# A change to a kernel

A Trainium2 kernel in Tile for eight cores. Each change is traced through the code before it is run; then its result is given, and at the end why.

## The inputs

From the reference program:

~~~python
kernel_name = 'mk_flamingo_gated_d1_seqx_r4_fad4f6'
~~~

The reference program's inputs, by name, type and shape, before any split over the cores:

~~~text
x: bfloat16 [8, 512, 256]
ctx_1024: bfloat16 [8, 512, 256]
g_xattn: bfloat16 [1]
g_ffn: bfloat16 [1]
L0_ffn_wq: bfloat16 [256, 256]
L0_ffn_wk: bfloat16 [256, 256]
L0_ffn_wv: bfloat16 [256, 256]
L0_ffn_wo: bfloat16 [256, 256]
L0_ffn_w_router: bfloat16 [256, 8]
L0_ffn_wg: bfloat16 [8, 256, 704]
L0_ffn_wu: bfloat16 [8, 256, 704]
L0_ffn_wd: bfloat16 [8, 704, 256]
L0_ffn_g1: bfloat16 [256]
L0_ffn_g2: bfloat16 [256]
~~~

## The kernel

This version passes the check below. Lines that stand in the diff are not repeated here, as marked.

~~~python
import numpy as np
import ml_dtypes
import concourse.bass as bass
from concourse import mybir
from concourse import dve_ops
F = mybir.ActivationFunctionType
A = mybir.AluOpType
AX = mybir.AxisListType
BF = mybir.dt.bfloat16
F32 = mybir.dt.float32
F16 = mybir.dt.float16
U32 = mybir.dt.uint32
I32 = mybir.dt.int32
ET = mybir.EngineType
C8 = ("core_a", "core_b", "hbm")
PSUM = bass.MemoryType.PSUM
BIG = 3.0e38
LO, HI = 1.0e-32, 1.0e33
HS = (0, 2, 1, 3, 4, 6)
WHY = "counts and offsets of 512 picks over 8 experts: 1..256 and 0..512 by construction"
def input_shard_spec():
    return {"x": (C8, None, None), "ctx_1024": (C8, None, None)}
def _consts():
    p = np.arange(128)
    ident = np.eye(128, dtype=np.float32)
    U = (p[:, None] < p[None, :]).astype(np.float32)
    ones = np.ones((128, 128), np.float32)
    inv = 1.0 / 10000.0 ** (np.arange(0, 16, 2, dtype=np.float32) / 16)
    t = np.arange(512, dtype=np.float32)
    fr = np.einsum("i,j->ij", t, inv).astype(np.float32)
    cos, sin = np.cos(fr), np.sin(fr)
    c16 = np.concatenate([cos, cos], -1).reshape(4, 128, 16).transpose(1, 0, 2).reshape(128, 64)
    s16 = np.concatenate([-sin, sin], -1).reshape(4, 128, 16).transpose(1, 0, 2).reshape(128, 64)
    cb = np.concatenate([U, ones, c16, s16], 1).astype(ml_dtypes.bfloat16)
    i8 = np.tile(np.arange(8, dtype=np.float32), (128, 1))
    mincnt = np.tile(np.repeat(np.array([1.0, 0.0], np.float32), 8), (128, 1))
    cf = np.concatenate([i8, mincnt], 1).astype(np.float32)
    i512 = np.tile(np.arange(512, dtype=np.float16), (128, 1))
    return ident.astype(ml_dtypes.bfloat16), cb, cf, i512
def bcast(ap, dims):
    return bass.AP(ap.tensor, ap.offset, [ap.ap[0]] + list(dims))
def kernel(tc, ins, outs):
    nc = tc.nc
    V, S, T, G, SY = nc.vector, nc.scalar, nc.tensor, nc.gpsimd, nc.sync
    out = outs[0]
    idn, cbn, cfn, ion = _consts()
    idd = nc.inline_tensor(idn, name="idd")
    cbd = nc.inline_tensor(cbn, name="cbd")
    cfd = nc.inline_tensor(cfn, name="cfd")
    iod = nc.inline_tensor(ion, name="iod")
    with tc.sbuf_pool(name="sb", bufs=1) as sb, \
            tc.sbuf_pool(name="wk", bufs=2) as wk, \
            tc.sbuf_pool(name="w1", bufs=1) as w1, \
            tc.sbuf_pool(name="pp", bufs=3) as pp, \
# ... lines 55 to 61 stand in the diff
        cp, xn, qp, kp = (big[:, i] for i in range(4))
        ident_t = sb.tile([128, 128], BF, name="ident_t")
        cf = sb.tile([128, 24], F32, name="cf")
        cb = sb.tile([128, 384], BF, name="cb")
        iota = sb.tile([128, 512], F16, name="iota")
        gx = sb.tile([128, 2], BF, name="gx")
        xs = ins["x"][0].rearrange("(t p) d -> p t d", p=128)
        cs_ = ins["ctx_1024"][0].rearrange("(t p) d -> p t d", p=128)
        SY.dma_start(out=x_sb[:, 0:1], in_=xs[:, 0:1])
        S.dma_start(out=c_sb[:, 0:2], in_=cs_[:, 0:2])
        SY.dma_start(out=c_sb[:, 2:4], in_=cs_[:, 2:4])
        S.dma_start(out=ident_t[:], in_=idd[:])
        SY.dma_start(out=x_sb[:, 1:4], in_=xs[:, 1:4])
        ident = ident_t[:]
        warm = sb.tile([128, 1], F32, name="warm")
        mh = sb.tile([128, 1], F32, name="mh")
        V.memset(warm[:], 0.0)
        S.activation(warm[:], warm[:], F.Exp)
        G.memset(mh[:], -0.5)
        def rsqrt(o, v):
            G.tensor_tensor(o, v, bcast(mh[:], [(0, v.free_size())]), A.pow)
        def flat(a):
            return a.rearrange("p t h c -> p (t h) c")
        qzs = [sb.tile([128, 4, 4, 128], BF, name=f"qz{i}") for i in range(3)]
        def qz_zero(i):
            G.memset(qzs[i][:].rearrange("p a b c -> p (a b c)").bitcast(F32), 0.0)
        S.dma_start(out=gx[:, 0:1], in_=bass.AP(ins["g_xattn"], 0, [[0, 128], [1, 1]]))
        S.dma_start(out=gx[:, 1:2], in_=bass.AP(ins["g_ffn"], 0, [[0, 128], [1, 1]]))
        tg = sb.tile([128, 2], F32, name="tg")
        S.activation(tg[:], gx[:], F.Tanh)
        va1 = sb.tile([128, 4, 16, 17], BF, name="va1")
        va2 = sb.tile([128, 4, 16, 17], BF, name="va2")
        SY.dma_start(out=cb[:], in_=cbd[:])
        SY.dma_start(out=cf[:], in_=cfd[:])
        SY.dma_start(out=iota[:], in_=iod[:])
        Umat, ones = cb[:, 0:128], cb[:, 128:256]
        cosv = cb[:, 256:320].rearrange("p (t f) -> p t f", t=4)
        sinv = cb[:, 320:384].rearrange("p (t f) -> p t f", t=4)
        iota8, mincnt = cf[:, 0:8], cf[:, 8:24]
        g12b = sb.tile([128, 2, 2], BF, name="g12b")
        SY.dma_start(out=g12b[:, 0, :], in_=ins["L0_ffn_g1"].rearrange("(k p) -> p k", p=128))
        SY.dma_start(out=g12b[:, 1, :], in_=ins["L0_ffn_g2"].rearrange("(k p) -> p k", p=128))
        g2b = sb.tile([128, 256], BF, name="g2b")
        SY.dma_start(out=g2b[:], in_=bass.AP(ins["L0_ffn_g2"], 0, [[0, 128], [1, 256]]))
        wqkv = sb.tile([128, 2, 768], BF, name="wqkv")
        for i, n in enumerate(("wq", "wk", "wv")):
            SY.dma_start(out=wqkv[:, :, i * 256:(i + 1) * 256], in_=ins["L0_ffn_" + n].rearrange("(k p) n -> p k n", p=128))
        wo = sb.tile([128, 2, 256], BF, name="wo")
        SY.dma_start(out=wo[:], in_=ins["L0_ffn_wo"].rearrange("(k p) n -> p k n", p=128))
        wr = sb.tile([128, 2, 8], BF, name="wr")
        SY.dma_start(out=wr[:], in_=ins["L0_ffn_w_router"].rearrange("(k p) n -> p k n", p=128))
        wg = sb.tile([128, 8, 2, 768], BF, name="wg")
        wu = sb.tile([128, 8, 2, 768], BF, name="wu")
        wd = sb.tile([128, 8, 6, 256], BF, name="wd")
        for e0 in range(0, 8, 4):
            es = slice(e0, e0 + 4)
            SY.dma_start(out=wg[:, es, :, 0:704], in_=ins["L0_ffn_wg"][es].rearrange("e (k p) h -> p e k h", p=128))
            SY.dma_start(out=wu[:, es, :, 0:704], in_=ins["L0_ffn_wu"][es].rearrange("e (k p) h -> p e k h", p=128))
            for e in range(e0, e0 + 4):
                SY.dma_start(out=wd[:, e, 0:5, :], in_=ins["L0_ffn_wd"][e, 0:640].rearrange("(i p) d -> p i d", p=128))
            SY.dma_start(out=wd[0:64, es, 5, :], in_=ins["L0_ffn_wd"][es, 640:704].rearrange("e p d -> p e d"))
        kT = sb.tile([128, 4, 512], BF, name="kT")
        kT2 = sb.tile([128, 4, 512], BF, name="kT2")
        st0 = sb.tile([128, 4, 6], F32, name="st0")
        mv0 = sb.tile([128, 4, 2], F32, name="mv0")
        ve0 = sb.tile([128, 4], F32, name="ve0")
        rs0 = sb.tile([128, 4], F32, name="rs0")
        def ev(E, d, src):
            (S.copy if E is S else V.tensor_copy)(d, src)
        def pad_g(src, dst, g, E):
            ps = psm.tile([128, 4, 128], BF, name="tp", tag="m")
            for t in range(4):
                T.transpose(ps[:, t, :], src[:, t, g * 4:(g + 1) * 4, :].rearrange("p a b -> p (a b)"), ident)
            ev(E, dst[:, g, :], ps[:].rearrange("p t c -> p (t c)"))
        def pad_t(src, dst, t, E, g0=0, g1=4):
            ps = psm.tile([128, 4, 128], BF, name="tp", tag="m")
            for g in range(g0, g1):
                T.transpose(ps[:, g, :], src[:, t, g * 4:(g + 1) * 4, :].rearrange("p a b -> p (a b)"), ident)
            ev(E, dst[:, g0:g1, t * 128:(t + 1) * 128], ps[:, g0:g1])
        def pad_q(src, ph, g0=0, g1=4):
            dst = qzs[ph % 3]
            t = ph % 4
            ps = psm.tile([128, 4, 128], BF, name="tp", tag="m")
            for g in range(g0, g1):
                T.transpose(ps[:, g, :], src[:, t, g * 4:(g + 1) * 4, :].rearrange("p a b -> p (a b)"), ident)
            for j in range(4):
                r = slice(32 * j, 32 * j + 32)
                V.tensor_copy(dst[r, g0:g1, j, :], ps[r, g0:g1])
        def ln0(t):
            V.bn_stats(st0[:, t, :], x_sb[:, t, :])
            V.bn_aggr(mv0[:, t, :], st0[:, t, :])
            V.tensor_scalar(ve0[:, t:t + 1], mv0[:, t, 1:2], 1e-5, None, A.add)
            rsqrt(rs0[:, t:t + 1], ve0[:, t:t + 1])
            V.tensor_scalar(xn[:, t, :, 0:16], x_sb[:, t, :].rearrange("p (h d) -> p h d", d=16), mv0[:, t, 0:1], rs0[:, t:t + 1], A.subtract, A.mult)
        def heads(a):
            return a.rearrange("p (h d) -> p h d", d=16)
        pool_start = tc.manual_schedule(engines={ET.Pool, ET.DVE, ET.PE})
        pool_start.__enter__()
        G.memset(xn[:, 0, :, 16:32], 0.0)
        qz_zero(0)
        V.memset(flat(cp)[:, :, 16:32], 0.0)
        V.memset(flat(cp)[:, :, 16:19], 1.0)
        for t in (2, 3):
            S.copy(cp[:, t, :, 0:16], heads(c_sb[:, t, :]))
        V.bn_stats(st0[:, 0, :], x_sb[:, 0, :])
        V.bn_aggr(mv0[:, 0, :], st0[:, 0, :])
        V.tensor_scalar(ve0[:, 0:1], mv0[:, 0, 1:2], 1e-5, None, A.add)
        rsqrt(rs0[:, 0:1], ve0[:, 0:1])
        for t in (0, 1):
            V.tensor_copy(cp[:, t, :, 0:16], heads(c_sb[:, t, :]))
        pad_g(cp, kT, 0, S)
        pad_g(cp, kT, 1, S)
        V.tensor_scalar(xn[:, 0, :, 0:16], heads(x_sb[:, 0, :]), mv0[:, 0, 0:1], rs0[:, 0:1], A.subtract, A.mult)
        pad_q(xn, 0, 0, 1)
        V.memset(flat(xn)[:, 16:64, 16:32], 0.0)
        G.memset(va1[:, :, :, 16:17], 1.0)
        for t in range(4):
            G.tensor_copy(va1[:, t, :, 0:16], heads(c_sb[:, t, :]))
        g12 = sb.tile([128, 2, 2], F32, name="g12")
        tgh = sb.tile([128, 1], F32, name="tgh")
# ... lines 182 to 187 stand in the diff
            for t in range(1, 4):
                V.bn_stats(st0[:, t, :], x_sb[:, t, :])
                V.bn_aggr(mv0[:, t, :], st0[:, t, :])
            V.tensor_scalar(ve0[:, 1:4], mv0[:, 1:4, 1], 1e-5, None, A.add)
            rsqrt(rs0[:, 1:4], ve0[:, 1:4])
            for t in range(1, 4):
                V.tensor_scalar(xn[:, t, :, 0:16], heads(x_sb[:, t, :]), mv0[:, t, 0:1], rs0[:, t:t + 1], A.subtract, A.mult)
            qz_zero(2)
            G.tensor_copy(g12[:], g12b[:])
            for k in range(2):
                G.tensor_scalar(wqkv[:, k, :], wqkv[:, k, :], g12[:, 0, k:k + 1], None, A.mult)
                G.tensor_scalar(wr[:, k, :], wr[:, k, :], g12[:, 1, k:k + 1], None, A.mult)
            G.memset(flat(qp)[:, :, 16:32], 0.0)
            G.memset(flat(kp)[:, :, 16:32], 0.0)
            G.memset(flat(kp)[:, :, 16:19], 1.0)
            G.memset(flat(qp)[:, :, 16:17], -200.0)
# ... lines 204 to 209 stand in the diff
                for c, v in ((16, 1), (17, 512), (18, 2), (19, 0)):
                    G.memset(cnts[i][:, c:c + 1], v)
            G.memset(wg[:, :, :, 704:768], 0.0)
            G.memset(wu[:, :, :, 704:768], 0.0)
            G.memset(wd[64:128, :, 5, :], 0.0)
        x1 = sb.tile([128, 4, 256], F32, name="x1")
        x2 = sb.tile([128, 4, 256], F32, name="x2")
        base = sb.tile([128, 4, 256], F32, name="base")
        l1 = sb.tile([128, 4, 16], F32, name="l1")
        l2 = sb.tile([128, 4, 16], F32, name="l2")
        hr = sb.tile([128, 4, 256], BF, name="hr")
        mine = sb.tile([128, 4, 256], BF, name="mine")
        hhs, sss, mxs, mis = [], [], [], []
        for hf in range(2):
            hhs.append(sb.tile([128, 2, 256], F32, name=f"hh{hf}"))
            sss.append(sb.tile([128, 2], F32, name=f"ss{hf}"))
            mxs.append(sb.tile([128, 2, 8], F32, name=f"mx{hf}"))
            mis.append(sb.tile([128, 2, 8], U32, name=f"mi{hf}"))
        def steps(ph, kTs, va, oh):
            causal, t = divmod(ph, 4)
            nb = t + 1 if causal else 4
            qz = qzs[ph % 3]
            units = [(g, kt) for g in range(4) for kt in range(nb)]
            n_mm = 16 * nb
            cnt = [0]
            res = []
            for i in range(0, len(units), 2):
                box = {}
                def st(i=i, box=box):
                    ps = pss.tile([128, 2, 512], F32, name="s", tag="s")
                    box["s"] = ps
                    for u in range(2):
                        g, kt = units[i + u]
                        T.matmul(ps[:, u, :], kTs[:, g, kt * 128:(kt + 1) * 128], qz[:, g].rearrange("p j q -> p (j q)"), start=True, stop=True)
                def ex(i=i, box=box):
                    P = pp.tile([128, 2, 512], BF, name="P", tag="P")
                    box["p"] = P
                    S.activation(P[:], box["s"][:], F.Exp, scale=0.25)
                    for u in range(2):
                        if causal and units[i + u][1] == t:
                            v = bcast(P[:, u, 0:1], [(128, 4), (1, 128)])
                            G.affine_select(v, v, [[0, 4], [1, 128]], A.is_ge, 0.0, base=0, channel_multiplier=-1)
                def pv(i=i, box=box):
                    if "o" not in oh:
                        oh["o"] = pso.tile([128, 512], F32, name="o", tag="o")[:, 0:272].rearrange("p (h c) -> p h c", c=17)
                    o = oh["o"]
                    for u in range(2):
                        g, kt = units[i + u]
                        for j in range(4):
                            h = 4 * g + j
                            cnt[0] += 1
                            T.matmul(o[:, h, :], box["p"][:, u, j * 128:(j + 1) * 128], va[:, kt, h, :],
                                     start=cnt[0] == 1, stop=cnt[0] == n_mm)
# ... lines 263 to 273 stand in the diff
            vv = wk.tile([128, 2], F32, name="vv")
            rr = wk.tile([128, 2], F32, name="rr")
            V.bn_stats(st[:], x1[:, t, :])
            V.bn_aggr(mv[:], st[:])
# ... lines 278 to 329 stand in the diff
            aoT = wk.tile([128, 2, 128], BF, name="aoT")
            ev(E, aoT[:], tp[:])
            yield
# ... lines 333 to 361 stand in the diff
            V.tensor_scalar(ms[:], ss[:], 1.0 / 256, 1e-6, A.mult, A.add)
            r2 = wk.tile([128, 2], F32, name="r2")
            rsqrt(r2[:], ms[:])
            ix = wk.tile([128, 2, 2], F32, name="ix")
            V.tensor_copy(ix[:], mi[:, :, 0:2])
            cm = wk.tile([128, 2, 2, 2, 8], F32, name="cm")
            ixb = bcast(ix[:], [(2, 2), (1, 2), (0, 8)])
            i8b = bcast(iota8, [(0, 2), (0, 2), (1, 8)])
            V.tensor_tensor(cm[:, 0], i8b, ixb, A.is_equal)
            V.tensor_tensor(cm[:, 1], i8b, ixb, A.is_gt)
            mm = wk.tile([128, 2, 2, 8], BF, name="mm")
            V.tensor_tensor(mm[:], cm[:, :, :, 0, :], cm[:, :, :, 1, :], A.add)
            yield
            rp = psm.tile([128, 2, 2, 8], F32, name="rp", tag="m")
            T.matmul(rp[:, 1].rearrange("p a b -> p (a b)"), ones, mm[:, :, 0, :], start=True, stop=False)
            T.matmul(rp[:, 1].rearrange("p a b -> p (a b)"), ones, mm[:, :, 1, :], start=False, stop=True)
            for t in range(2):
                T.matmul(rp[:, 0, t, :], Umat, mm[:, 0, t, :], start=True, stop=False)
                T.matmul(rp[:, 0, t, :], ones, mm[:, 1, 0, :], start=False, stop=False)
# ... lines 381 to 435 stand in the diff
                G.tensor_scalar(base[:, tt, :], hhs[hf][:, t, :], tg[:, 1:2], None, A.mult)
                G.tensor_tensor(base[:, tt, :], base[:, tt, :], x1[:, tt, :], A.add)
        def hidden(hf):
            xe, eoT, cnt = xes[hf], eoTs[hf], cnts[hf]
            vals = {}
            for en, m0 in ((ET.PE, 0), (ET.DVE, 0), (ET.Activation, 0), (ET.Pool, 8)):
                _, v = nc.values_load_multi_w_load_instructions(cnt[0:1, m0:20], engines=[en], min_val=0, max_val=512,
                                                                skip_runtime_bounds_check_because=WHY)
                vals[en] = [None] * m0 + list(v)
            rP, rA, rD, rE = [], [], [], []
            for e in range(8):
                v = vals[ET.PE]
                r = T.shape_register(hf * 8 + e)
                T.move_shape([r], [[(v[16], v[e])]])
                rP.append(r)
                v = vals[ET.DVE]
                r = V.shape_register(hf * 8 + e)
                V.move_shape([r], [[(v[16], v[e]), (v[17], v[18])]])
                rD.append(r)
                r = V.shape_register(16 + hf * 8 + e)
                V.move_shape([r], [[(v[16], v[e])]])
                rE.append(r)
                v = vals[ET.Activation]
                r = S.shape_register(hf * 8 + e)
                S.move_shape([r], [[(v[16], v[e]), (v[17], v[18])]])
                rA.append(r)
            def xcopy(e):
                xE = xep.tile([128, 2, 256], BF, name="xE")
                if e == 0:
                    V.tensor_copy(xE[:], xe[:, :, bass.ds(vals[ET.DVE][8], 256)])
# ... lines 466 to 477 stand in the diff
                if e == 7:
# ... lines 479 to 543 stand in the diff
            st = steps(t, kT, va1, oh)
            st[-1][3].append(lambda t=t, oh=oh: active.append(x_post(t, oh["o"])))
            allst += st
# ... lines 547 to 559 stand in the diff
        pad_q(xn, 0, 1, 2)
        pad_q(xn, 0, 2, 4)
        pool_start.__exit__(None, None, None)
        with tc.manual_schedule(engines={ET.Pool}):
            pool_setup()
        n = len(allst)
        def advance():
# ... lines 567 to 607 stand in the diff
                mkbase(1)
                drain()
                active.append(combine(1))
                drain()
                send(1)
        for hf in range(2):
            for t in range(2):
                tt = hf * 2 + t
                (SY if t == 0 else S).dma_start(out=out[:, tt * 128:(tt + 1) * 128, :].rearrange("r p d -> p r d"), in_=everies[hf][:, :, t * 256:(t + 1) * 256])
~~~

## The check

Each version is built for the chip and then run in the instruction-level simulator with its race detector on. The run must end, and the outputs must be finite and agree with the reference within bounds. A version can fail by a data race, a semaphore race, a deadlock, NaN or inf, wrong values, a read of memory that it has not written, or a refusal by the build. The simulator fills memory that was never written with NaN and refuses most reads of bytes that still belong to an earlier tile. Tile gives a tile its slot at its first write; tiles of one tag take their slots in the order in which the code first writes them, while other ready work may be reordered; a deadlock over slots is found when the kernel is built.

## Change 1, to the kernel above

~~~diff
--- before.py
+++ after.py
@@ -55,7 +55,7 @@
             tc.sbuf_pool(name="xep", bufs=2) as xep, \
             tc.tile_pool(name="pss", bufs=2, space=PSUM) as pss, \
             tc.tile_pool(name="pso", bufs=1, space=PSUM) as pso, \
-            tc.tile_pool(name="psm", bufs=2, space=PSUM) as psm:
+            tc.tile_pool(name="psm", bufs=3, space=PSUM) as psm:
         x_sb = sb.tile([128, 4, 256], BF, name="x_sb")
         c_sb = sb.tile([128, 4, 256], BF, name="c_sb")
         big = sb.tile([128, 4, 4, 16, 32], BF, name="big", tag="big")
@@ -182,6 +182,9 @@
         eEs = [sb.tile([128, 2, 256], BF, name=f"eE{i}") for i in range(2)]
         xes = [sb.tile([128, 2, 768], BF, name=f"xe{i}") for i in range(2)]
         eoTs = [sb.tile([128, 2, 768], BF, name=f"eoT{i}") for i in range(2)]
+        ntg = sb.tile([128, 1], F32, name="ntg")
+        sk = sb.tile([128, 2, 2, 512], BF, name="sk")
+        sel = sb.tile([128, 2, 512], BF, name="sel")
         cnts = [sb.tile([1, 20], I32, name=f"cnt{i}") for i in range(2)]
         def pool_setup():
             qz_zero(1)
@@ -204,6 +207,7 @@
             G.memset(qp[0:32, 0, :, 16:17], -40.0)
             G.memset(va2[:, :, :, 16:17], 1.0)
             G.tensor_scalar(tgh[:], tg[:, 1:2], 0.5, None, A.mult)
+            G.tensor_scalar(ntg[:], tg[:, 1:2], -0.5, None, A.mult)
             for i in range(2):
                 G.memset(eEs[i][:], 0.0)
                 G.memset(xes[i][:, :, 512:768], 0.0)
@@ -263,11 +267,11 @@
                 res.append([st, ex, pv, [], []])
             return res
         def x_post(t, o):
+            tight = t >= 2
             rc = l1[:, t, :]
             pr = wk.tile([128, 16, 16], F32, name="pr")
-            with tc.high_priority():
-                V.reciprocal(rc, o[:, :, 16])
-                V.tensor_tensor(pr[:], o[:, :, 0:16], bcast(rc, [(1, 16), (0, 16)]), A.mult)
+            V.reciprocal(rc, o[:, :, 16])
+            V.tensor_tensor(pr[:], o[:, :, 0:16], bcast(rc, [(1, 16), (0, 16)]), A.mult)
             V.scalar_tensor_tensor(x1[:, t, :], pr[:].rearrange("p a b -> p (a b)"), tg[:, 0:1], x_sb[:, t, :], A.mult, A.add)
             st = wk.tile([128, 6], F32, name="st")
             mv = wk.tile([128, 2], F32, name="mv")
@@ -278,52 +282,68 @@
             V.tensor_scalar(vv[:, 0:1], mv[:, 1:2], 1.0 + 1e-6, 1e-11, A.mult, A.add)
             V.tensor_scalar(vv[:, 1:2], mv[:, 1:2], 1e-5, None, A.add)
             rsqrt(rr[:], vv[:])
+            yield
+            yield
+            if not tight:
+                yield
             xr = wk.tile([128, 256], BF, name="xr")
             V.tensor_scalar(xr[:], x1[:, t, :], mv[:, 0:1], rr[:, 0:1], A.subtract, A.mult)
-            for _ in range((5, 5, 4, 3)[t]):
-                yield
+            yield
             tp = psm.tile([128, 2, 128], BF, name="tp2", tag="m")
             for k in range(2):
                 T.transpose(tp[:, k, :], xr[:, k * 128:(k + 1) * 128], ident)
+            if not tight:
+                yield
             xrT = wk.tile([128, 2, 128], BF, name="xrT")
             V.tensor_copy(xrT[:], tp[:])
             yield
+            pv = psm.tile([128, 256], F32, name="pv", tag="m")
+            for k in range(2):
+                T.matmul(pv[:], xrT[:, k, :], wqkv[:, k, 512:768], start=k == 0, stop=k == 1)
             pq = psm.tile([128, 512], F32, name="pq", tag="m")
             for i in range(2):
                 for k in range(2):
                     T.matmul(pq[:, i * 256:(i + 1) * 256], xrT[:, k, :], wqkv[:, k, i * 256:(i + 1) * 256], start=i + k == 0, stop=i + k == 2)
             yield
-            pv = psm.tile([128, 256], F32, name="pv", tag="m")
-            for k in range(2):
-                T.matmul(pv[:], xrT[:, k, :], wqkv[:, k, 512:768], start=k == 0, stop=k == 1)
             pq3 = pq[:].rearrange("p (h f) -> p h f", f=16)
             t1 = w1.tile([128, 32, 16], BF, name="t1")
             t2 = w1.tile([128, 32, 16], BF, name="t2")
             c = cosv[:, t, :]
             s0, s1 = sinv[:, t, 0:8], sinv[:, t, 8:16]
+            V.tensor_copy(va2[:, t, :, 0:16], heads(pv[:]))
             V.tensor_tensor(t1[:], pq3, bcast(c, [(0, 32), (1, 16)]), A.mult)
+            if not tight:
+                yield
             V.tensor_tensor(t2[:, :, 0:8], pq3[:, :, 8:16], bcast(s0, [(0, 32), (1, 8)]), A.mult)
             V.tensor_tensor(t2[:, :, 8:16], pq3[:, :, 0:8], bcast(s1, [(0, 32), (1, 8)]), A.mult)
+            yield
+            V.tensor_tensor(qp[:, t, :, 0:16], t1[:, 0:16, :], t2[:, 0:16, :], A.add)
             V.tensor_tensor(kp[:, t, :, 0:16], t1[:, 16:32, :], t2[:, 16:32, :], A.add)
-            V.tensor_tensor(qp[:, t, :, 0:16], t1[:, 0:16, :], t2[:, 0:16, :], A.add)
-            V.tensor_copy(va2[:, t, :, 0:16], heads(pv[:]))
-            for _ in range((4, 4, 2, 2)[t]):
-                yield
+            G.tensor_scalar(x2[:, t, :], x1[:, t, :], mv[:, 0:1], rr[:, 1:2], A.subtract, A.mult)
+            yield
+            if t == 3:
+                pad_q(qp, 4 + t)
+            else:
+                ps = psm.tile([128, 4, 128], BF, name="tp", tag="m")
+                for g in range(4):
+                    T.transpose(ps[:, g, :], qp[:, t, g * 4:(g + 1) * 4, :].rearrange("p a b -> p (a b)"), ident)
+                qc = wk.tile([128, 4, 128], BF, name="qc")
+                V.tensor_copy(qc[:], ps[:])
+                for j in range(4):
+                    r = slice(32 * j, 32 * j + 32)
+                    SY.dma_start(out=qzs[(4 + t) % 3][r, :, j, :], in_=qc[r])
+            yield
             pad_t(kp, kT2, t, V)
-            yield
-            pad_q(qp, 4 + t)
-            G.tensor_scalar(x2[:, t, :], x1[:, t, :], mv[:, 0:1], rr[:, 1:2], A.subtract, A.mult)
         def s_post(tt, o):
             hf, t = divmod(tt, 2)
-            E = S if tt == 3 else V
+            lastt = tt == 3
+            E = S if lastt else V
             hh, ss = hhs[hf], sss[hf]
             rc = l2[:, tt, :]
             ao = wk.tile([128, 256], BF, name="ao")
-            with tc.high_priority():
-                V.reciprocal(rc, o[:, :, 16])
-                V.tensor_tensor(heads(ao[:]), o[:, :, 0:16], bcast(rc, [(1, 16), (0, 16)]), A.mult)
-            for _ in range(3):
-                yield
+            V.reciprocal(rc, o[:, :, 16])
+            V.tensor_tensor(heads(ao[:]), o[:, :, 0:16], bcast(rc, [(1, 16), (0, 16)]), A.mult)
+            yield
             tp = psm.tile([128, 2, 128], BF, name="tp3", tag="m")
             for k in range(2):
                 T.transpose(tp[:, k, :], ao[:, k * 128:(k + 1) * 128], ident)
@@ -333,29 +353,34 @@
             ph = psm.tile([128, 256], F32, name="ph", tag="m")
             for k in range(2):
                 T.matmul(ph[:], aoT[:, k, :], wo[:, k, :], start=k == 0, stop=k == 1)
+            if lastt:
+                yield
             hb = wk.tile([128, 256], BF, name="hb")
-            if tt == 3:
+            if lastt:
                 V.tensor_tensor(hb[:], ph[:], x2[:, tt, :], A.add)
             V.tensor_tensor(hh[:, t, :], ph[:], x2[:, tt, :], A.add)
-            if tt < 3:
+            if not lastt:
                 G.tensor_copy(hb[:], hh[:, t, :])
-            yield
+                yield
             yield
             tp = psm.tile([128, 2, 128], BF, name="tp4", tag="m")
             for k in range(2):
                 T.transpose(tp[:, k, :], hb[:, k * 128:(k + 1) * 128], ident)
+            sq = w1.tile([128, 256], F32, name="sq")
+            if lastt:
+                S.activation(sq[:], hh[:, t, :], F.Square, accum_out=ss[:, t:t + 1])
+                yield
+            else:
+                V.tensor_tensor_reduce(sq[:], hh[:, t, :], hh[:, t, :], 1.0, 0.0, A.mult, A.add, ss[:, t:t + 1])
             hbT = wk.tile([128, 2, 128], BF, name="hbT")
             ev(E, hbT[:], tp[:])
             yield
             lp = psm.tile([128, 8], F32, name="lp", tag="m")
             for k in range(2):
                 T.matmul(lp[:], hbT[:, k, :], wr[:, k, :], start=k == 0, stop=k == 1)
+            if lastt:
+                yield
             V.max_with_indices(mxs[hf][:, t, :], mis[hf][:, t, :], lp[:])
-            sq = w1.tile([128, 256], F32, name="sq")
-            if tt == 3:
-                S.activation(sq[:], hh[:, t, :], F.Square, accum_out=ss[:, t:t + 1])
-            else:
-                V.tensor_tensor_reduce(sq[:], hh[:, t, :], hh[:, t, :], 1.0, 0.0, A.mult, A.add, ss[:, t:t + 1])
         def route(hf):
             hh, ss, mx, mi = hhs[hf], sss[hf], mxs[hf], mis[hf]
             ms = wk.tile([128, 2], F32, name="ms")
@@ -381,55 +406,59 @@
                 T.matmul(rp[:, 0, t, :], ones, mm[:, 1, 1, :], start=False, stop=t == 0)
                 if t == 1:
                     T.matmul(rp[:, 0, t, :], ones, mm[:, 0, 0, :], start=False, stop=True)
+            yield
             V.tensor_tensor(cnts[hf][:, 0:16], rp[0:1, 1].rearrange("p a b -> p (a b)"), mincnt[0:1, :], A.max)
             pm = wk.tile([128, 2, 2, 8], F32, name="pm")
             V.tensor_tensor(pm[:], bcast(rp[:, 0], [(8, 2), (0, 2), (1, 8)]), cm[:, 0], A.mult)
             pos = wk.tile([128, 2, 2], F32, name="pos")
             V.tensor_reduce(pos[:], pm[:], AX.X, A.add)
-            sel = w1.tile([128, 2, 512], BF, name="sel")
-            s0 = w1.tile([128, 2, 512], BF, name="s0")
-            for t in range(2):
-                V.tensor_scalar(s0[:, t, :], iota[:], pos[:, t, 0:1], None, A.is_equal)
-                V.scalar_tensor_tensor(sel[:, t, :], iota[:], pos[:, t, 1:2], s0[:, t, :], A.is_equal, A.add)
-            for t in range(2):
-                tt = hf * 2 + t
-                V.scalar_tensor_tensor(hr[:, tt, :], hh[:, t, :], r2[:, t:t + 1], g2b[:], A.mult, A.mult)
-            xe = xes[hf]
-            for _ in range(3):
-                yield
-            for dk in range(2):
-                xp = psm.tile([128, 512], F32, name="xp", tag="m")
-                for c in range(2):
-                    for t in range(2):
-                        T.matmul(xp[:, c * 256:(c + 1) * 256], hr[:, hf * 2 + t, dk * 128:(dk + 1) * 128], sel[:, t, c * 256:(c + 1) * 256],
-                                 start=c + t == 0, stop=c + t == 2)
-                    yield
-                if dk == 0 or hf == 0:
-                    V.tensor_copy(xe[:, dk, 0:512], xp[:])
-                else:
-                    S.copy(xe[:, dk, 0:512], xp[:])
             df = wk.tile([128, 2], F32, name="df")
             V.tensor_tensor(df[:], mx[:, :, 0], mx[:, :, 1], A.subtract)
             V.tensor_tensor(df[:], df[:], r2[:], A.mult)
             th = wk.tile([128, 2], F32, name="th")
             S.activation(th[:], df[:], F.Tanh, scale=0.5)
-            w12 = wk.tile([128, 2, 2], F32, name="w12")
-            G.tensor_scalar(w12[:, 0, :], th[:], 1.0, tgh[:], A.add, A.mult)
-            G.tensor_scalar(w12[:, 1, :], th[:], -1.0, 1.0, A.mult, A.add)
-            G.tensor_scalar(w12[:, 1, :], w12[:, 1, :], tgh[:], None, A.mult)
+            wb = wk.tile([128, 2, 2], BF, name="wb")
+            G.tensor_scalar(wb[:, 0, :], th[:], 1.0, tgh[:], A.add, A.mult)
+            G.tensor_scalar(wb[:, 1, :], th[:], ntg[:], tgh[:], A.mult, A.add)
+            for t in range(2):
+                for k in range(2):
+                    V.tensor_scalar(sk[:, k, t, :], iota[:], pos[:, t, k:k + 1], None, A.is_equal)
+            yield
+            for t in range(2):
+                tt = hf * 2 + t
+                V.scalar_tensor_tensor(hr[:, tt, :], hh[:, t, :], r2[:, t:t + 1], g2b[:], A.mult, A.mult)
+            for t in range(2):
+                V.tensor_tensor(sel[:, t, :], sk[:, 0, t, :], sk[:, 1, t, :], A.add)
+            yield
+            yield
+            xe = xes[hf]
+            for dk in range(2):
+                xp = psm.tile([128, 512], F32, name="xp", tag="m")
+                for t in range(2):
+                    T.matmul(xp[:], hr[:, hf * 2 + t, dk * 128:(dk + 1) * 128], sel[:, t, :], start=t == 0, stop=t == 1)
+                yield
+                ev(V if dk == 0 else S, xe[:, dk, 0:512], xp[:])
+            rt[hf] = (wb,)
+        def route_w(hf):
+            (wb,) = rt[hf]
+            wp = psm.tile([128, 4], F32, name="wp", tag="m")
+            n = 0
+            for c in range(4):
+                for t in range(2):
+                    for k in range(2):
+                        T.matmul(wp[:, c:c + 1], sk[:, k, t, c * 128:(c + 1) * 128], wb[:, k, t:t + 1], start=n == 0, stop=n == 15)
+                        n += 1
+            yield
+            ws = wk.tile([128, 4], F32, name="ws")
+            V.tensor_copy(ws[:], wp[:])
             swT = wk.tile([128, 4, 256], BF, name="swT")
             for t in range(2):
-                sw = w1.tile([128, 512], BF, name="sw")
-                sv = w1.tile([128, 512], BF, name="sv")
-                V.tensor_scalar(sw[:], iota[:], pos[:, t, 0:1], w12[:, 0, t:t + 1], A.is_equal, A.mult)
-                V.tensor_scalar(sv[:], iota[:], pos[:, t, 1:2], w12[:, 1, t:t + 1], A.is_equal, A.mult)
-                V.tensor_tensor(sw[:], sw[:], sv[:], A.add)
-                yield
                 tp = psm.tile([128, 4, 128], BF, name="tp5", tag="m")
                 for c in range(4):
-                    T.transpose(tp[:, c, :], sw[:, c * 128:(c + 1) * 128], ident)
-                V.tensor_copy(swT[:, :, t * 128:(t + 1) * 128], tp[:])
-            rt[hf] = swT
+                    T.transpose(tp[:, c, :], sel[:, t, c * 128:(c + 1) * 128], ident)
+                yield
+                ev(S if hf == 0 else V, swT[:, :, t * 128:(t + 1) * 128], tp[:])
+            rt[hf] = (ws, swT)
         def mkbase(hf):
             for t in range(2):
                 tt = hf * 2 + t
@@ -466,12 +495,30 @@
                 else:
                     S.copy(xE[:], xe[:, :, bass.ds(vals[ET.Activation][8 + e], 256)])
                 return xE
+            def gu_mm(e, ip, xE):
+                gu = pss.tile([128, 2, 2, 256], F32, name="gu", tag="s")
+                for a, w in enumerate((wg, wu)):
+                    for i in range(2):
+                        for k in range(2):
+                            c = (ip * 2 + i) * 128
+                            T.matmul(gu[:, i, a, :].shape_from_register(rP[e]), w[:, e, k, c:c + 128],
+                                     xE[:, k, :].shape_from_register(rP[e]), start=k == 0, stop=k == 1)
+                sl = wk.tile([128, 3, 256], BF, name="sl")
+                sp = bcast(sl[:], [(512, 2), (1, 256)])
+                S.activation(sp.shape_from_register(rA[e]), gu[:, :, 0].shape_from_register(rA[e]), F.Silu)
+                return gu, sp
+            def mul(e, ip, hT, gu, sp):
+                h_ = bcast(hT[:, HS[2 * ip]], [(512, 2), (1, 256)])
+                V.custom_op(dve_ops.TENSOR_MUL_SAT, out=h_.shape_from_register(rD[e]),
+                            in0=gu[:, :, 1].shape_from_register(rD[e]), in1=sp.shape_from_register(rD[e]), s0=BIG, s1=-BIG)
             def down(e, hT):
                 dp = psm.tile([128, 2, 256], F32, name="dp", tag="m")
                 for dk in range(2):
                     for i in range(6):
                         T.matmul(dp[:, dk, :].shape_from_register(rP[e]), wd[:, e, i, dk * 128:(dk + 1) * 128],
                                  hT[:, HS[i], :].shape_from_register(rP[e]), start=i == 0, stop=i == 5)
+                return dp
+            def down_ev(e, dp):
                 eE = eEs[e % 2]
                 for dk in range(2):
                     V.tensor_copy(eE[:, dk].shape_from_register(rE[e]), dp[:, dk].shape_from_register(rE[e]))
@@ -479,65 +526,64 @@
                     V.tensor_copy(eoT[:, :, bass.ds(vals[ET.DVE][8 + e], 256)], eE[:])
                 else:
                     G.tensor_copy(eoT[:, :, bass.ds(vals[ET.Pool][8 + e], 256)], eE[:])
-            it = 0
-            nxt = xcopy(0)
-            prev = None
-            for e in range(8):
-                xE = nxt
-                if e < 7:
-                    nxt = xcopy(e + 1)
-                hT = wk.tile([128, 7, 256], BF, name="hT")
-                for ip in range(3):
-                    gu = pss.tile([128, 2, 2, 256], F32, name="gu", tag="s")
-                    for a, w in enumerate((wg, wu)):
-                        for i in range(2):
-                            for k in range(2):
-                                c = (ip * 2 + i) * 128
-                                T.matmul(gu[:, i, a, :].shape_from_register(rP[e]), w[:, e, k, c:c + 128],
-                                         xE[:, k, :].shape_from_register(rP[e]), start=k == 0, stop=k == 1)
-                    sl = wk.tile([128, 3, 256], BF, name="sl")
-                    sp = bcast(sl[:], [(512, 2), (1, 256)])
-                    h_ = bcast(hT[:, HS[2 * ip]], [(512, 2), (1, 256)])
-                    S.activation(sp.shape_from_register(rA[e]), gu[:, :, 0].shape_from_register(rA[e]), F.Silu)
-                    V.custom_op(dve_ops.TENSOR_MUL_SAT, out=h_.shape_from_register(rD[e]),
-                                in0=gu[:, :, 1].shape_from_register(rD[e]), in1=sp.shape_from_register(rD[e]), s0=BIG, s1=-BIG)
-                    if ip == 1 and prev is not None:
-                        down(*prev)
-                        prev = None
+            units = [(e, ip) for e in range(8) for ip in range(3)]
+            xE = {0: xcopy(0)}
+            hT, pend, dps = {}, {}, {}
+            for u in range(24 + 3):
+                if u < 24:
+                    e, ip = units[u]
+                    if ip == 0:
+                        hT[e] = wk.tile([128, 7, 256], BF, name="hT")
+                    pend[u] = gu_mm(e, ip, xE[e])
+                    if ip == 1 and e < 7:
+                        xE[e + 1] = xcopy(e + 1)
+                if u >= 1 and u - 1 in pend:
+                    e, ip = units[u - 1]
+                    mul(e, ip, hT[e], *pend.pop(u - 1))
+                if u >= 4 and (u - 4) % 3 == 0:
+                    dps[(u - 4) // 3] = down((u - 4) // 3, hT[(u - 4) // 3])
+                if u >= 5 and (u - 5) % 3 == 0:
+                    e = (u - 5) // 3
+                    down_ev(e, dps[e])
+                if u < 26:
                     yield
-                prev = (e, hT)
-            down(*prev)
-            yield
         def combine(hf):
-            swT = rt[hf]
+            ws, swT = rt[hf]
             eoT = eoTs[hf]
-            ep = psm.tile([128, 4, 256], BF, name="ep", tag="m")
             eo = w1.tile([128, 4, 256], BF, name="eo")
             for cc in range(2):
-                for c in range(2 * cc, 2 * cc + 2):
+                ep = psm.tile([128, 2, 256], BF, name="ep", tag="m")
+                for c in range(2):
                     for dk in range(2):
-                        T.transpose(ep[:, c, dk * 128:(dk + 1) * 128], eoT[:, dk, c * 128:(c + 1) * 128], ident)
-                if cc == 0:
-                    V.tensor_copy(eo[:, 0:2], ep[:, 0:2])
-                else:
-                    S.copy(eo[:, 2:4], ep[:, 2:4])
-                yield
-            yield
+                        T.transpose(ep[:, c, dk * 128:(dk + 1) * 128], eoT[:, dk, (cc * 2 + c) * 128:(cc * 2 + c + 1) * 128], ident)
+                if hf == 0:
+                    yield
+                for c in range(2):
+                    ch = cc * 2 + c
+                    if cc == 0:
+                        V.tensor_scalar(eo[:, ch, :], ep[:, c, :], ws[:, ch:ch + 1], None, A.mult)
+                    else:
+                        S.mul(eo[:, ch, :], ep[:, c, :], ws[:, ch:ch + 1])
+            if hf == 0:
+                yield
             for t in range(2):
                 tt = hf * 2 + t
                 y = psm.tile([128, 256], F32, name="y", tag="m")
                 for c in range(4):
                     T.matmul(y[:], swT[:, c, t * 128:(t + 1) * 128], eo[:, c, :], start=c == 0, stop=c == 3)
+                if hf == 0:
+                    yield
                 V.tensor_tensor(mine[:, tt, :], y[:], base[:, tt, :], A.add)
-                yield
         rt = {}
         active = []
-        last = []
         def drain():
             while active:
                 for gen in list(active):
                     if next(gen, active) is active:
                         active.remove(gen)
+        def after(*gens):
+            for gen in gens:
+                yield from gen
         allst = []
         for t in range(4):
             oh = {}
@@ -547,13 +593,12 @@
         for t in range(4):
             oh = {}
             st = steps(4 + t, kT2, va2, oh)
-            st[-1][3].append(lambda t=t, oh=oh: active.append(s_post(t, oh["o"])) if t < 3 else last.append(s_post(3, oh["o"])))
+            st[-1][3].append(lambda t=t, oh=oh: active.append(after(s_post(1, oh["o"]), route(0)) if t == 1 else s_post(t, oh["o"])))
             allst += st
         for i, g in ((0, 2), (1, 3)):
             allst[i][4].append(lambda g=g: pad_g(cp, kT, g, V))
         for i, t in ((2, 1), (6, 2), (9, 3)):
             allst[i][4].append(lambda t=t: pad_q(xn, t))
-        allst[-8][3].append(lambda: active.append(route(0)))
         with tc.high_priority():
             allst[0][0]()
             allst[1][0]()
@@ -567,41 +612,38 @@
             for gen in list(active):
                 if next(gen, active) is active:
                     active.remove(gen)
-        with tc.manual_schedule(engines={ET.PE}):
+        MAN = {ET.PE, ET.DVE, ET.Activation, ET.Pool}
+        with tc.manual_schedule(engines=MAN):
             for i in range(n + 1):
                 if i < n:
-                    with tc.high_priority():
-                        allst[i][1]()
-                        if i + 2 < n:
-                            allst[i + 2][0]()
+                    allst[i][1]()
+                    if i + 2 < n:
+                        allst[i + 2][0]()
                     for f in allst[i][4]:
                         f()
                 if i > 0:
                     allst[i - 1][2]()
-                advance()
-                if i > 0:
                     for f in allst[i - 1][3]:
                         f()
-        def after(*gens):
-            for gen in gens:
-                yield from gen
-        with tc.manual_schedule(engines={ET.PE}):
-            active.append(after(last[0], route(1)))
-            for _ in range(2):
                 advance()
+            chain = active.pop()
+            drain()
+            active.append(after(chain, route(1)))
+            advance()
             active.append(hidden(0))
+            active.append(route_w(0))
             drain()
+            mkbase(0)
         every2 = sb.tile([128, 2, 8, 512], BF, name="every", tag="big")
         everies = [every2[:, i] for i in range(2)]
         with tc.collective(replica_groups=[list(range(8))], shared_outs=[every2[:]], sems=2) as cc:
             def send(hf):
                 cc.remote_dma_broadcast_einops(everies[hf], mine[:, 2 * hf:2 * hf + 2].rearrange("p t d -> p (t d)"), remote_sem=cc.sems[hf], repeat="R p f -> S p R f")
                 cc.wait_inc(cc.sems[hf], 16, acquire=[everies[hf]])
-            with tc.manual_schedule(engines={ET.PE}):
-                mkbase(0)
+            with tc.manual_schedule(engines=MAN):
                 active.append(hidden(1))
                 advance()
-                active.append(combine(0))
+                active.append(after(combine(0), route_w(1)))
                 for _ in range(8):
                     advance()
                 send(0)
~~~

### Trace

1. Inventory, in diff order.
 - `psm` goes from 2 to 3 buffers.
 - New `sb` tiles are `ntg`, `sk` [128,2,2,512] BF and `sel` [128,2,512] BF.
 - `pool_setup` writes `ntg`.
 - `x_post` has new yield points. `pv` comes before `pq`, and for t<3 the query scatter is a copy to `qc` plus four SY DMAs into `qzs`.
 - `s_post` has new yields, with the square moved earlier.
 - `route` keeps one-hots in `sk` and weights in bf16 `wb`. A new `route_w` makes `ws` and an unweighted `swT`.
 - `hidden` becomes a 27-trip software pipeline.
 - `combine` scales rows by `ws` and uses two `ep` tiles.
 - The drivers put PE, DVE, Activation and Pool all in program order, with `advance()` after the `[3]` hooks.

2. PSUM space. `pss` holds 2 tiles of 2×512×4 = 4096 B, so 4 banks; `pso` takes 1; `psm` takes 3 (largest tile 2048 B). The total is 8 banks, and the Trainium skill's PSUM page gives 8 per partition. It fits exactly.

3. SBUF space, per partition.
 - Large `sb` tiles: 20480 (x, c, big) + 2144 (constants) + 12288 (qzs) + 4352 (va) + 4640 (g2b, wqkv, wo, wr) + 73728 (experts) + 8192 (kT, kT2) + 12288 (x1, x2, base) + 4096 (hr, mine) + 4096 (hh) + 2048 (eE) + 12288 (xe, eoT) + 6144 (sk, sel) = 166784.
 - Small ones take about 1500.
 - `wk` is about 13136×2 = 26272, `w1` 5120, `pp` 6144, `xep` 2048.
 - The sum is about 207868 against about 208 KiB. The growth is about 2 KiB, because `sel`, `s0`, `sw` and `sv` leave `w1`. It fits with about 5 KiB left.

4. Main loop clock. Phases 0..3 have 8 steps each; phases 4..7 have 2, 4, 6 and 8, so n = 52. `x_post(0)` is appended at i=8 and runs its first segment in that same i, reading `o`. The next `pso` write is `allst[8][2]()` at i=9, traced later. The single `o` slot is free in program order.

5. Do the DMAs into `qzs` hit a phase still reading? Phase 4 uses `qzs[1]`, last read by phase 1 scores (steps 8..15, traced by i=13).
 - `x_post(0)`: start 8, `tp` at 12, `pv`/`pq` at 14, `t1` 15, `t2` 16, `qp` 17, scatter 18, `pad_t` 19. Scores of phase 4 are traced at i=30.
 - `x_post(1)`: scatter to `qzs[2]` at 26; phase 2 scores end at 21.
 - `x_post(2)` (tight): 24, scatter to `qzs[0]` at 31, `pad_t` 32. Phase 3 scores end at 29 and phase 6 begins at 36.
 - `x_post(3)`: `pad_q` on `qzs[1]` at 39, `pad_t` at 40. Phase 4 scores end at 31, phase 7 begins at 42.

 Every order is write after old reads and before new ones. Tile makes the waits, including the DMA completion.

6. Is the DMA's layout the same as `pad_q`? `qzs[(4 + t) % 3][r, :, j, :]` is [32,4,128] and `qc[r]` is [32,4,128], same partitions on both sides. The old copy was `dst[r, g0:g1, j, :]` from `ps[r, g0:g1]`. It is identical; the partition sits only in dim 0, and the DMA reads SBUF, not PSUM.

7. With four engines in program order, can `psm` starve? Tiles alive across yields have to stay at three or fewer.
 - i=36: `pv` and `pq` of `x_post(3)` are held, and `ph` of `s_post(0)` is opened and consumed. Three.
 - `s_post(1)` runs 38..43, then `route(0)`: `rp` at 44, read at 45; `xp` at 48 and 49; end at 50. `s_post(2)` runs 44..49 with self-contained tiles. At 48, `xp` and `tp4`: two.

 No deadlock there.

8. `chain = active.pop()` at the end: at i=52 `s_post(3)` is appended and takes its first segment. `route(0)` ended at 50, `s_post(2)` at 49. The list holds exactly that generator, and `rt[0]` was set at 50 before `route_w(0)` unpacks it.

9. Drain rounds with [chain, hidden(0), route_w(0)].
 - R0 leaves `ph` and `wp`.
 - R1 frees both and leaves `tp5`.
 - R2: `tp4` opens, then the old `tp5` is copied and a second opens; peak two.
 - R3 frees both.
 - R4: `lp` and `dp`.
 - R6: `rp`. R7: `rp` is read, `dp` opens.
 - R10: `xp` and `dp`. R11: next `xp`, with `dp` evacuated.

 Never above three. `route(1)` rewrites `sk` at R7 and `sel` at R8; `route_w(0)` last read them by R2. Closed.

10. `hidden` by hand. u=0: `gu_mm(0)`. u=1: `gu_mm(1)`, `xcopy(1)`, `mul(0)`. u=2 needs the first `gu` and `sl` slots, released by `mul(0)`.
 - u=4: `down(0)`, with mul (0,2) done at u=3; u=5: `down_ev(0)`.
 - Middle, e=3: `hT[3]` first written at u=10; its slot held `hT[1]`, last read by `down(1)` at u=7.
 - `xcopy(e+1)` at u=3e+1 reuses the tile last read at u=3e-1.
 - Last: `mul` of unit 23 at u=24, `down(7)` at 25, `down_ev(7)` at 26.

 All eight are emitted in expert order, so the overlapping 256-column writes of `eoT` still end with the right owner.

11. Arithmetic. Old weights were (th+1)·tgh and (1−th)·tgh. The second is now th·`ntg` + `tgh` with `ntg` = −0.5·tg, the same. `wp` takes `sk[:, k, t, chunk]` as lhsT, so out[slot] is the weight of the one pick at that slot. Then `eo` row × `ws[:, ch]` and unweighted `swT` give the old product. bf16 rounding of one weight is no worse than the former bf16 `sw`.

12. Does the `wp` flag scheme hold? `start=n == 0` only, on disjoint columns. The PSUM page of the Trainium skill says first_mm clears the bank's bits, and later matmuls overwrite where clear and add where set. Columns 1..3 start clear; each column gets four addends. Correct. `xp` is 512 fp32, one bank, one group of two.

13. Operands. `wb` is written on Pool from SBUF `th`, `ntg`, `tgh`, both pointer scalars fp32. `ntg` is written in `pool_setup`, before the loop. `S.mul(eo, ep, ws[...])` takes a per-partition scale; the Trainium skill says ScalarE's scale may be a [128,1] pointer, and ScalarE may read bf16 PSUM. V's multiply has one PSUM tensor. `every2` still reuses `big` long after its last reader at i=40.

14. Tail. `hidden(1)` u=0, then eight rounds with `combine(0)` and `route_w(1)`. `mine` rows 0 and 1 are traced by the sixth round, before `send(0)`. Peak psm is `dp` plus one or two others. `route_w(1)` finishes in the drain, before `combine(1)` unpacks `rt[1]`. `mkbase(0)` precedes `combine(0)`, `mkbase(1)` precedes `combine(1)`.

15. Weighing: no fault met. The riskiest new access is the DMA scatter into `qzs`, closed by the counts in step 5; next is three-slot `psm` under strict order, closed in steps 7 and 9. What remains uncertain is SBUF margin and the builder's acceptance of `S.mul` with a pointer. The forecast is a pass.

Verdict before the run: it passes the check (chance of passing: 80 in 100).

### Result

The version passed the check.

## Why change 1 passed

A near version deadlocked:

~~~text
concourse.bass_interp.DeadlockException: Deadlock detected!
Tile every_2189 (needed by I-2191, InstRemoteDMABroadcastHostgenTriggerAnt from kernel.py::644) is waiting for a slot of tag 'big' of pool 'sb' (bufs=1); all of that tag's slots are held by big_120.
Tile o_946 (needed by I-947, InstMatmult from kernel.py::265) is waiting for a slot of tag 'o' (without tag= or offset=, a tile's tag is its name) of pool 'pso' (bufs=1); all of that tag's slots are held by o_767.
[cut]
~~~

From that version to this one:

~~~diff
--- before.py
+++ after.py
@@ -56,5 +56,5 @@
             tc.tile_pool(name="pss", bufs=2, space=PSUM) as pss, \
             tc.tile_pool(name="pso", bufs=1, space=PSUM) as pso, \
-            tc.tile_pool(name="psm", bufs=2, space=PSUM) as psm:
+            tc.tile_pool(name="psm", bufs=3, space=PSUM) as psm:
         x_sb = sb.tile([128, 4, 256], BF, name="x_sb")
         c_sb = sb.tile([128, 4, 256], BF, name="c_sb")
@@ -546,10 +546,6 @@
                     e = (u - 5) // 3
                     down_ev(e, dps[e])
-                if u == 25:
-                    dps[7] = down(7, hT[7]) if 7 not in dps else dps[7]
                 if u < 26:
                     yield
-            if 7 in dps and units:
-                pass
         def combine(hf):
             ws, swT = rt[hf]
@@ -628,8 +624,7 @@
                 if i > 0:
                     allst[i - 1][2]()
-                advance()
-                if i > 0:
                     for f in allst[i - 1][3]:
                         f()
+                advance()
             chain = active.pop()
             drain()
~~~

Most fragile is the handover of the one `o` slot: `pso` has `bufs=1`, and `MAN` fixes program order on both PE and DVE. The printed loop traces the hooks before `advance()`, so `x_post(3)` reads the old `o` at i=32. The first `pv` of phase 4 writes the next `o` at i=33.

In the near version `advance()` came first. At i=33 PE had traced that `pv`, then `pad_t` of `x_post(2)`, and only then came the `V.reciprocal` of `x_post(3)`. PE waits for the slot; the slot waits for the reciprocal; DVE runs `pad_t`'s copy first; that copy needs transposes behind the blocked `pv`. The message's `o_946` waiting on `o_767` is that cycle, likely phases 4 and 3, since the list is cut. `every_2189` waiting on `big_120` likely follows from it.

The old kernel used the same order safely: only PE was manual.

`bufs=3` closes a second cycle: at i=36 `pv` and `pq` are held while `ph` opens, and DVE reads `ph` first. Two slots would hang there even with the hooks moved (not run).

The rule, in-order engines plus a slot freed only after its tile's last use, here a read, comes from the code and the message.

On a chip. No chip run of this version is shown, and a pass in the simulator leaves that open.

The trace in hindsight. The forecast was right. Step 4 holds the deciding fact, the old `o` read at i=8 before the write at 9, but tests only phase 0. A dangerous handover is phase 3 to 4, where `pad_t` of `x_post(2)` is at i=32, before the `pv` of i=33. Step 7 closes the other risk correctly: three `psm` tiles at i=36. Step 15 names the `qzs` scatter as riskiest and leaves out the `o` handover, the one the near run's message shows. Space rested partly on estimated small tiles; the pass settles it, along with the builder's acceptance of `S.mul` with a pointer scale.

To carry over. When a change fixes program order on both the writing and reading engines, check at every handover of a single-slot tile that its last read is traced before the next write; where it is traced after, no reader-engine work ahead of that read may need writer-engine work traced after the write. Count the live slots of shared tags the same way.
